# A change to a kernel

A Trainium2 kernel in raw Bass. Each change is traced through the code before it is run; then its result is given, and at the end why.

## The inputs

From the reference program:

~~~python
kernel_name = 'mk_adaln_d1_jaxref_r4_bd6188'
_drawn_inputs = setup_inputs
def setup_inputs(seed: int=0):
    np.random.seed(seed)
    _w = jnp.asarray
    def _L0_attn_setup():
        import jax, jax.numpy as jnp
        import numpy as np
        D_MODEL = 256
        N_HEADS = 16
        SEQ_LEN = 512
        BATCH = 4
        D_HEAD = D_MODEL // N_HEADS
        key = jax.random.key(seed)
        ks = jax.random.split(key, 5)
        s = 1.0 / np.sqrt(D_MODEL)
        x = jax.random.normal(ks[0], (BATCH, SEQ_LEN, D_MODEL), dtype=jnp.float32)
        W_qkv = jax.random.uniform(ks[1], (3 * D_MODEL, D_MODEL), jnp.float32, -s, s)
        b_qkv = jax.random.uniform(ks[2], (3 * D_MODEL,), jnp.float32, -s, s)
        W_o = jax.random.uniform(ks[3], (D_MODEL, D_MODEL), jnp.float32, -s, s)
        b_o = jax.random.uniform(ks[4], (D_MODEL,), jnp.float32, -s, s)
        return {'x': x, 'W_qkv': W_qkv, 'b_qkv': b_qkv, 'W_o': W_o, 'b_o': b_o}
    _L0_attn_in = _L0_attn_setup()
    def _L0_ffn_setup():
        import jax, jax.numpy as jnp
        import numpy as np
        D_MODEL, D_FF, N_EXPERTS, TOP_K = (256, 512, 8, 2)
        B, S = (2, 512)
        key = jax.random.key(seed)
        k1, k2, k3, k4 = jax.random.split(key, 4)
        scale = 0.02
        return {'x': jax.random.normal(k1, (B, S, D_MODEL), dtype=jnp.float32), 'gate_w': jax.random.normal(k2, (D_MODEL, N_EXPERTS), dtype=jnp.float32) * scale, 'w1': jax.random.normal(k3, (N_EXPERTS, D_MODEL, D_FF), dtype=jnp.float32) * scale, 'w2': jax.random.normal(k4, (N_EXPERTS, D_FF, D_MODEL), dtype=jnp.float32) * scale}
    _L0_ffn_in = _L0_ffn_setup()
    _L0_c = _w((lambda *s: np.random.randn(*s).astype(np.float32) * 0.05)(4, 256))
    _L0_wmod = _w((lambda *s: np.random.randn(*s).astype(np.float32) * 0.05)(256, 6 * 256) * 256 ** (-0.5))
    _d = {'L0_attn_x': _L0_attn_in['x'], 'L0_attn_W_qkv': _L0_attn_in['W_qkv'], 'L0_attn_b_qkv': _L0_attn_in['b_qkv'], 'L0_attn_W_o': _L0_attn_in['W_o'], 'L0_attn_b_o': _L0_attn_in['b_o'], 'L0_ffn_gate_w': _L0_ffn_in['gate_w'], 'L0_ffn_w1': _L0_ffn_in['w1'], 'L0_ffn_w2': _L0_ffn_in['w2'], 'L0_c': _L0_c, 'L0_wmod': _L0_wmod}
    _x0 = _d['L0_attn_x']
    _d['L0_attn_x'] = jax.random.normal(jax.random.fold_in(jax.random.key(seed), 1), (4, 1024, 256), dtype=_x0.dtype)
    del _x0
    return _d
def setup_inputs(seed=0):
    import zlib
    import numpy as np
    out = dict(_drawn_inputs(seed))
    spreads = {}
    factors = {'L0_attn_W_qkv': 7.467,
     'L0_attn_b_qkv': 8.0,
     'L0_attn_W_o': 5.903,
     'L0_attn_b_o': 21.513,
     'L0_ffn_gate_w': 4.912,
     'L0_ffn_w1': 4.274,
     'L0_ffn_w2': 4.233,
     'L0_c': 3.062,
     'L0_wmod': 3.011}
    for name, (base, spread) in spreads.items():
        noise = np.random.default_rng([zlib.crc32(name.encode()), seed]).standard_normal(out[name].shape)
        drawn = base * np.exp(spread * noise) if base else spread * noise
        out[name] = jnp.asarray(drawn.astype(out[name].dtype))
    for name, factor in factors.items():
        out[name] = (out[name] * factor).astype(out[name].dtype)
    return out
~~~

## The kernel

This version passes the check below. Parts that the changes do not touch are left out, as marked.

~~~python
from contextlib import ExitStack
import concourse.bass as bass
from concourse import mybir
F32 = mybir.dt.float32
FR = mybir.dt.float32r
BF16 = mybir.dt.bfloat16
I32 = mybir.dt.int32
U32 = mybir.dt.uint32
ACT = mybir.ActivationFunctionType
ALU = mybir.AluOpType
AX = mybir.AxisListType
B, T, D, H = 4, 1024, 256, 16
NT = T // 128
E, FF = 8, 512
NG = 4 * B
NEG = -1.0e30
EPS = 1e-5
NW = 24
LAG = 3
SLOTS = 5
SEGS = ((0, 3), (3, 4))
NTILES = tuple(((b1 - b0) * T * 2 + E * 127) // 128 for b0, b1 in SEGS)
TILES = [(s, i) for s in range(len(SEGS)) for i in range(NTILES[s])]
NF = len(TILES)
ZEROS = [(i, a, min(a + 6, n)) for i, n in enumerate(NTILES) for a in range(0, n, 6)]
SPLIT_A, SPLIT_B = (6, 7, 0, 1, 2), (3, 4, 5)
MAXES = []
for _f in range(2):
    for _h in range(4):
        for _q in range(4 * _f, 4 * _f + 4):
            if _f:
                MAXES += [(_h, _q, 0, 4, False), (_h, _q, 4, _q + 1, True)]
            else:
                MAXES.append((_h, _q, 0, _q + 1, True))
NM0 = sum(q < 4 for _, q, *_ in MAXES)
LEAD = 22
AHEAD = 10
SCORES = [(f, j, p) for f in range(2) for j in range(4 * f + 4) for p in range(2)]
ROWS = [(which, n, part) for which, parts in enumerate(((0, 0, 0, 1, 1, 2), (0, 1, 2, 0, 1, 0)))
        for part in range(3) for n in range(6) if parts[n] == part]
def slot_of(g):
    return (g - (NG - 3)) % 3
def is_cut(n):
    f, j, _ = SCORES[n]
    return j >= 4 * f
def schedule():
    order, at, now = [], {}, [0]
    def run(parts):
        for n, (delay, step) in enumerate(parts):
            if delay and n:
                at.setdefault(now[0] + delay, []).insert(0, [(0, step)] + parts[n + 1:])
                return
            order.append(step)
    def place(w, k, parts):
        at.setdefault(NW * w + k, []).append(parts)
    def stats(b):
        return ([(min(n, 1), ("stat", b, n)) for n in range(NT)]
                + [(1, ("rstd", 1, b, n, 2)) for n in range(3)])
    def stats0(half):
        return ([(0, ("stat", 0, 4 * half + n)) for n in range(4)]
                + [(0, ("rstd", 1, 0, n, half)) for n in range(3)])
    def ln2(b, wait=3, pace=1):
        parts, d = [], 0
        for n in range(NT):
            parts.append((d, ("stat2", b, n)))
            d = 1 if n % pace == pace - 1 else 0
        parts += [(d, ("rstd", 2, b, 0, 2)), (1, ("rstd", 2, b, 1, 2)), (1, ("rstd", 2, b, 2, 2)), (0, ("x2", b))]
        return parts + [(1 if tp else wait, ("h2", b, tp)) for tp in range(4)]
    def recip(u, wait=11):
        return [(0, ("lsum", u)), (wait, ("recip", u)), (1, ("lrec", u)), (1, ("lrep", u))]
    def logits(b, tp):
        return [(0, ("lgt", b, tp)), (1, ("lg", b, tp))]
    def route(s):
        return [(min(n, 1), ("route", s, n)) for n in range(8)]
    def gather(s, n):
        return [(0, ("gat", s, n)), (2, ("comb", s, n)), (1, ("out_st", s, n))]
    def one(*step):
        return [(0, step)]
    nm, nw = len(MAXES), NW
    place(-3, 0, one("mod"))
    for half in range(2):
        place(-3, 0, stats0(half))
    for half in range(2):
        place(-3, 1, [(0, ("norm", 0, half)), (0, ("tr", 0, 0, half)), (0, ("tr", 0, 1, half))])
        for which in range(2):
            place(-3, 1, [(0, ("qk", 0, which, half)), (0, ("qk_hi", 0, which, half)), (0, ("qk_lo", 0, which, half))])
    place(-3, 1, one("sd", 0))
    for tp in range(4):
        place(-3, 2 + tp, one("v", 0, tp))
    for b in range(B):
        w = 4 * b - 3
        if b:
# ... lines 93 to 95 left out
            for tp in range(4):
                place(w + 1, 2 + 2 * tp, one("v", b, tp))
        if b:
            place(w - 1, 4, stats(b))
        for tp in range(4):
            place(max(3, w + 1), (8, 16, 12, 12)[b] + 2 * tp, one("bias", b, tp))
    for u in range(2 * B):
        for n in range(4 if u else 0):
            which, half = n // 2, n % 2
            place(2 * u - 3, 11 + 2 * n, [(0, ("qk", u, which, half)), (1, ("qk_hi", u, which, half)), (2, ("qk_lo", u, which, half))])
        if u:
            place(2 * u - 3, 23, one("sd", u))
        if u < 2 * B - 1:
            place(2 * u + 2, LAG + 2, recip(u, 8))
            place(2 * u + 2, 18, one("div", u))
    place(0, 5, one("mod2"))
    place(0, 9, one("gates"))
    place(0, 13, one("bvo"))
    for z in range(len(ZEROS)):
        place(z // 8, 2 * (z % 8), one("zero", z))
    for b in range(B - 1):
        for tp, k in enumerate((18, 20, 21, 23)):
            place(4 * b + 4, k, one("out", b, tp))
    for b in range(B - 2):
        place(4 * b + 7, 10, ln2(b))
        for tp in range(4):
            place(4 * b + 8, 4 + 2 * tp, logits(b, tp))
    place(NG - 3, 1, ln2(B - 2, 4, 4))
    for tp in range(4):
        place(NG - 3, 11 + 2 * tp, logits(B - 2, tp))
    place(NG - 3, 20, route(0))
    for n in range(3 * NT):
        place(NG - 2, min(n + 3, nw + 1), one("scat", 0, n))
    for i in range(4):
        place(NG - 3, 4 + 4 * i, one("wload", 0, i))
        place(NG - 1, 2 + 3 * i, one("wload", 1, i))
    for g in range(NG):
        place(g - 2, 2 if g else 0, one("rep", g))
        for f, k in enumerate((nw - LEAD + NM0 // 2, nw - LEAD + nw)):
            place(g - 1, k, [(0, ("cmax", g, f)), (2, ("crow", g, f))])
        if g < NG - 1:
            place(g + 1, LAG + 1, one("od", g))
        for n, (f, j, p) in enumerate(SCORES):
            if p == 1:
                place(g, n + LAG - (AHEAD if (g, f) == (0, 0) else 0), one("pv", g, f, j))
    for t in range(-3 * nw, NG * nw + LAG + 1):
        now[0] = t
        w, k = divmod(t, nw)
        fill = []
        if 0 <= (t + LEAD) // nw < NG:
            g, m = divmod(t + LEAD, nw)
            fill = [("max", g, 2 * m), ("max", g, 2 * m + 1)]
        score = (w, k) if 0 <= w < NG and t >= 8 else (0, t + AHEAD) if 0 <= t + AHEAD < 8 else None
        if score:
            order.append(("score", *score, 0))
        if fill:
            order.append(fill[0])
        if score:
            order.append(("score", *score, 1))
        order += fill[1:]
        while at.get(t):
# ... lines 157 to 163 left out
    def place(k, parts):
        at.setdefault(k, []).append(parts)
    place(0, recip(2 * B - 1, 2))
    place(6, one("div", 2 * B - 1))
    for tp in range(4):
        place(8 + tp, one("out", B - 1, tp))
    place(13, ln2(B - 1, 1, 4))
    for tp in range(4):
# ... lines 172 to 207 left out
def seg_tiles(s):
    return (SEGS[s][1] - SEGS[s][0]) * NT
SIGNALS = {
    "mod": {"px": 1, "mod": 2},
    "mod2": {"px": 1, "mod2": 6},
    "gates": {"px": 1, "gt": 1, "gd": 16, "gb": 16 * B},
# ... lines 214 to 222 left out
    "sd": {"sd0": 32, "sd1": 32, "sd2": 32},
    "rep": {"cz": lambda g: int(g >= 3), **{f"rep{i}": (lambda g, i=i: 192 * (slot_of(g) == i)) for i in range(3)}},
    "max": {"m": 1, "mx": 1},
    "cmax": {"cp": lambda g, f: 5 + f},
    "crow": {"px": 1, "ct": 1, "cd": 16, "crow0": lambda g, f: 16 * (f == 0), "crow1": lambda g, f: 16 * (f == 1)},
    "score": {"st": 1, "exp": 1},
    "pv": {"pv": 1, "os": lambda g, f, j: int(j == 4 * f + 3)},
    "od": {"od0": lambda g: 80 * (g % 2 == 0), "od1": lambda g: 80 * (g % 2)},
# ... lines 231 to 245 left out
    "scat": {"scat0": lambda s, n: 32 * (s == 0), "scat1": lambda s, n: 32 * (s == 1)},
    "zero": {"zero": 16},
    "wload": {"w0": lambda i, n: 16 * (i == 0), "w1": lambda i, n: 16 * (i == 1)},
    "split": {"sp_a": lambda i, n: 3, "sp_d": lambda i, n: (2, 5)[n], "sp_p": lambda i, n: (0, 3)[n]},
# ... lines 250 to 252 left out
    "turnh": {"ft": 1, "hhi": 1, "hlo": 1},
    "down": {"fy": 1, "yo": 1},
    "ystore": {f"ys{i}": (lambda t, i=i: 16 * (t % 4 == i)) for i in range(4)},
    "gat": {**{f"yg{i}": (lambda s, n, i=i: 32 * (n % 3 == i)) for i in range(3)},
            **{f"xr{i}": (lambda s, n, i=i: 16 * (n % 3 == i)) for i in range(3)}},
    "comb": {"comb": 4},
    "out_st": {f"o{i}": (lambda s, n, i=i: 16 * (n % 3 == i)) for i in range(3)},
}
FIRST = {"c0": 16, "gbb": 16 * B, "wm0": 16, "wm1": 16, "ld_xa": 16, "ld_x0": 16, "ld_x1": 16, "ld_x2": 16, "ld_x3": 16, "ld_w": 16, "ld_bq": 16, "ld_o": 48, "ld_gw": 16,
         "ld_io": 16, "const": 18, "cs": 1, "po0": 1}
PX_READER = {"mod": ("mod", 1), "mod2": ("mod2", 1), "gates": ("gt", 1), "tr": ("hT", 1), "v": ("v", 1), "qk": ("sf", 1),
             "crow": ("ct", 1), "bvo": ("bvo", 1), "out": ("oa", 1), "lgt": ("h2t", 1), "lg": ("lg", 1), "route": ("route", 1)}
EARLY = {("tr", 0, 0, 0): 0, ("tr", 0, 1, 0): 1, ("qk", 0, 0, 0): 3, ("qk", 0, 1, 0): 4, ("tr", 0, 0, 1): 2, ("tr", 0, 1, 1): 5,
         ("qk", 0, 0, 1): 6, ("qk", 0, 1, 1): 0, ("v", 0, 0): 3, ("v", 0, 1): 4, ("v", 0, 2): 5, ("v", 0, 3): 6}
XN_LAST = {"tr": "px", "gates": "gd", "out": "om", "lg": "px"}
class Signal:
    def __init__(self, sem):
        self.sem, self.n, self.before, self.after = sem, 0, {}, {}
class Lane:
    def __init__(self, eng):
        self.eng, self.seen = eng, {}
    def wait_ge(self, sig, value):
        if value > self.seen.get(sig, 0):
            self.eng.wait_ge(sig.sem, value)
            self.seen[sig] = value
def adaln_block(nc, x, wqkvT, b_qk, b_v, woT, b_o, gate_w, w1, w2, cT, wmod, iota, out):
    ctx = ExitStack()
    def sb(name, shape, dt=F32, c=None):
        return (c or ctx).enter_context(nc.sbuf_tensor(name, shape, dt))
    def ps(name, shape, c=None):
        return (c or ctx).enter_context(nc.psum_tensor(name, shape, F32))
    with ctx:
        ident = sb("ident", [128, 128])
        identb = sb("identb", [128, 128], BF16)
        MT = sb("MT", [128, 128], BF16)
        XB = sb("XB", [128, NT, D])
        G3 = sb("G3", [128, B, 3, D])
        SBB, CBB, GA = [G3[:, :, i, :] for i in range(3)]
        MOD = sb("MOD", [128, 12, B])
        MS = sb("MS", [128, 4, B])
        LG = sb("LG", [128, B * NT, E])
        V8 = sb("V8", [128, B * NT, 8])
        I8 = sb("I8", [128, B * NT, 8], U32)
        IF = sb("IF", [128, B * NT, 2])
        TW = sb("TW", [128, 2, B * NT])
        OH = sb("OH", [128, 2, B * NT, E], BF16)
        OM = sb("OM", [128, B * NT, E], BF16)
        CC = sb("CC", [128, 25, E])
        TI = sb("TI", [128, E], I32)
        TC = sb("TC", [128, E + 1])
        TF = sb("TF", [128, E])
        DS = sb("DS", [128, 2, B * NT], U32)
        TQ = sb("TQ", [1, 64])
        TE = sb("TE", [1, len(SEGS), 64], I32)
        IO = sb("IO", [128, 64])
        LOW = sb("LOW", [128, 128], BF16)
        ONE = sb("ONE", [128, 128], BF16)
        XN = sb("XN", [128, 4, D])
        H2 = XN[:, 0:2, :].rearrange("p a (k n) -> p (a k) n", k=2)
        BNS = sb("BNS", [128, 2, 6])
        MV = sb("MV", [128, B * NT, 2])
        RS = sb("RS", [128, B * NT])
        RT = sb("RT", [128, B * NT])
        VE = sb("VE", [128, B * NT])
        GW = sb("GW", [128, 2, E])
        att = ExitStack()
        XA = sb("XA", [128, (B - 1) * NT, D], F32, att)
        hT = sb("hT", [128, 2, T], F32, att)
        W = sb("W", [128, 2, 768], F32, att)
        SF = sb("SF", [128, 2, 512], F32, att)
        V = [sb("V0", [128, NT, H, 17], F32, att)]
        SP = sb("SP", [128, 3, 2, T], BF16, att)
        QK = sb("QK", [128, 3, 4, 2, T], BF16, att)
        PR = sb("PR", [128, SLOTS, 2, 512], F32, att)
        V.append(sb("V1", [128, NT, H, 17], F32, att))
        MK = sb("MK", [128, 512], BF16, att)
        OS = sb("OS", [128, 2, T], F32, att)
        JK = sb("JK", [128, 2, 512], BF16, att)
        MXA = sb("MXA", [128, 2, 4, 8], F32, att)
        MXF = sb("MXF", [128, 2, 4, 4], F32, att)
        CR = sb("CR", [128, 4, 4], F32, att)
        CP = sb("CP", [128, 3, 4, 4], BF16, att)
        CT = sb("CT", [48, 2, 128], BF16, att)
        BO = sb("BO", [128, D], F32, att)
        OP = sb("OP", [128, 2, T], F32, att)
        LP = sb("LP", [128, T], F32, att)
        LC = LP[:, 0:64]
        BVB = LP[:, 0:256].rearrange("p (c n) -> p c n", c=2)
        WO = sb("WO", [128, 2, D], F32, att)
        BQ = sb("BQ", [128, 4], F32, att)
        BV = sb("BV", [128, 2], F32, att)
        CS = sb("CS", [128, 2, B], F32, att)
        TM = sb("TM", [128, 2, D], F32, att)
        GBO = TM[:, 0, :]
# ... lines 347 to 350 left out
        XL = sb("XL", [128, 3, D], F32, ffn)
        XT = sb("XT", [128, 2, 2, 2, 128], FR, ffn)
        HS = sb("HS", [128, 2, FF], F32, ffn)
        HT = sb("HT", [128, 2, 2, 4, 128], FR, ffn)
        YO = sb("YO", [128, 4, D], F32, ffn)
# ... lines 356 to 360 left out
        YG = sb("YG", [128, 3, 2, D], F32, ffn)
        XR = sb("XR", [128, 3, D], F32, ffn)
        AC = sb("AC", [128, 3, D], F32, ffn)
        GB = sb("GB", [128, B, D], F32, ffn)
        ffn.close()
        LOWS, HIGHS = (W1L, W2L), (W1H, W2H)
        PX = ps("PX", [128, 512])
        pat = ExitStack()
        PS = [ps(f"PS{i}", [128, 512], pat) for i in range(3)]
        PM = [ps(f"PM{i}", [128, 512], pat) for i in range(3)]
        PO = ps("PO", [128, 512], pat)
        pat.close()
        pff = ExitStack()
        PXT = ps("PXT", [128, 4, 128], pff)
        PH = [ps(f"PH{i}", [128, 512], pff) for i in range(2)]
        PHT = [ps(f"PHT{i}", [128, 4, 128], pff) for i in range(2)]
        PY = [ps(f"PY{i}", [128, 512], pff) for i in range(2)]
        pff.close()
        CD = nc.dram_tensor("CD", [NG, 2, 48, 128], BF16).ap()
        SD = nc.dram_tensor("SD", [2 * B, 3, 2, 128, T], BF16).ap()
        LD = nc.dram_tensor("LD", [2 * B, 8, T], F32).ap()
        GD = nc.dram_tensor("GD", [32, 128], F32).ap()
        X2 = nc.dram_tensor("X2", [B, T, D], F32).ap()
        XS = [nc.dram_tensor(f"XS{i}", [128 * n, D], F32).ap() for i, n in enumerate(NTILES)]
        YS = [nc.dram_tensor(f"YS{i}", [128 * n, D], F32).ap() for i, n in enumerate(NTILES)]
        LR = nc.dram_tensor("LR", [2 * B, 8, T], F32).ap()
        order = schedule()
        names = dict.fromkeys(n for by in (FIRST, *SIGNALS.values()) for n in by)
        S = {n: Signal(ctx.enter_context(nc.semaphore(f"s_{n}"))) for n in names}
# ... lines 390 to 412 left out
        def after(name, *step):
            return S[name], S[name].after[step]
        def px_free(lane, step):
            if px_before[step] is not None:
                name, add = PX_READER[px_before[step][0]]
                lane.wait_ge(S[name], S[name].before[px_before[step]] + add)
        def xn_free(lane, step):
            if xn_before[step] is not None:
                name = XN_LAST[xn_before[step][0]]
                lane.wait_ge(*after(name, *xn_before[step]))
        def bank(step):
            return (*PM, *PS, PX)[EARLY.get(step, 6)]
        def bank_free(lane, i):
            name, add = PX_READER[px_seen[i][0]]
            lane.wait_ge(S[name], S[name].before[px_seen[i]] + add)
        def sub_done(lane, key, stage):
            lane.wait_ge(*after("sub_d" if key[0] == 0 else "sub_p", stage, *key))
        def sd_done(lane, u, part):
            lane.wait_ge(*after(f"sd{part}", "sd", u))
        def xt(n0, n1):
            return XA[:, n0:n1, :] if n0 < (B - 1) * NT else XB[:, n0 - (B - 1) * NT:n1 - (B - 1) * NT, :]
        def x2_tiles(b):
            return X2[b].rearrange("(t p) d -> p t d", p=128)
        def store_wait(lane, s):
            last = {}
            for t, (seg, _) in enumerate(TILES):
                if seg == s:
                    last[t % 4] = t
            for y, t in last.items():
                lane.wait_ge(*after(f"ys{y}", "ystore", t))
        def od_wait(lane, g):
            lane.wait_ge(*after(f"od{g % 2}", "od", g))
        def sync_program(eng):
# ... lines 446 to 455 left out
            for b in range(1, B):
                eng.dma_start(xt(b * NT, (b + 1) * NT),
                              x[b].rearrange("(t p) d -> p t d", p=128)).then_inc(S[f"ld_x{b}"].sem, 16)
            eng.dma_start(GW[:, :, :], gate_w.rearrange("(k p) n -> p k n", p=128)).then_inc(S["ld_gw"].sem, 16)
            eng.dma_start(IO[:, :], iota.partition_broadcast(128)).then_inc(S["ld_io"].sem, 16)
            for step in order:
                kind, *a = step
                if kind == "zero":
                    i, a0, a1 = ZEROS[a[0]]
                    sp.wait_ge(S["const"], 18)
                    eng.dma_start(XS[i][128 * a0:128 * a1, :].rearrange("(a p) n -> p a n", p=128),
                                  TM[:, 0:1, :].broadcast_to([128, a1 - a0, D])).then_inc(S["zero"].sem, 16)
                elif kind == "gates":
                    sp.wait_ge(*after("gt", "gates"))
                    eng.dma_start(GD, XN[0:32, 0, 0:128]).then_inc(S["gd"].sem, 16)
                    sp.wait_ge(*after("gd", "gates"))
                    for b in range(B):
                        eng.dma_start(G3[:, b, :, :].rearrange("p t (k n) -> p t k n", k=2),
                                      GD.rearrange("(t k b) n -> b t k n", k=2, b=B)[b, 0:3].partition_broadcast(128)
                                      ).then_inc(S["gb"].sem, 16)
                elif kind == "rep":
                    g = a[0]
                    r, u, r0 = slot_of(g), g // 2, 64 * (g % 2)
                    if g >= 3:
                        sp.wait_ge(*after("st", "score", g - 3, len(SCORES) - 1, 1))
                    for which, n, part in ROWS[0:6 if g == 0 else 12]:
                        sd_done(sp, u, part)
                        eng.dma_start(QK[16 * n:16 * n + 16, r, :, which, :],
                                      SD[u, part, which, r0:r0 + 64, :].rearrange("(h r) t -> r h t", r=16)
                                      ).then_inc(S[f"rep{r}"].sem, 16)
                elif kind == "sd":
                    u = a[0]
# ... lines 488 to 495 left out
                elif kind == "crow":
# ... lines 497 to 500 left out
                    sp.wait_ge(*after("m", "max", g, (NM0, len(MAXES))[f] - 1))
                    eng.dma_start(QK[96:99, slot_of(g), :, 0, 512 * f:512 * f + 512],
                                  CD[g, f].rearrange("(s h q) n -> s h (q n)", s=3, h=4)).then_inc(S[f"crow{f}"].sem, 16)
                elif kind == "od":
# ... lines 505 to 537 left out
                elif kind == "wload":
# ... lines 539 to 545 left out
                    else:
                        sp.wait_ge(*after("st", "score", NG - 2, len(SCORES) - 1, 1))
                    dst, src = (W1L, w1) if i == 0 else (W2L, w2)
                    eng.dma_start(dst[:, 2 * n:2 * n + 2, :, :].bitcast(F32),
# ... lines 550 to 583 left out
        def gpsimd_program(eng):
            po = Lane(eng)
            const = S["const"].sem
            done = {n: 0 for n in ("const", "sub_p", "cz", "gbo", "div_p", "om", "bias", "h2", "sp_p")}
            newest = []
            def turn(name):
                if newest:
                    po.wait_ge(S[newest[0]], done[newest[0]])
                done[name] += 1
                newest[:] = [name]
            turn("const")
            eng.memset(ident[:, :], 0.0).then_inc(const, 1)
            turn("const")
            eng.affine_select(out=ident[:, :], in_=ident[:, :], compare_op=ALU.not_equal, fill=1.0, base=0,
                              pattern=[[-1, 128]], channel_multiplier=1).then_inc(const, 1)
            turn("const")
            eng.memset(MK[:, :], 0.0).then_inc(const, 1)
            turn("const")
            eng.affine_select(out=MK[:, 384:512], in_=MK[:, 384:512], compare_op=ALU.is_ge, fill=NEG, base=0,
                              pattern=[[-1, 128]], channel_multiplier=1).then_inc(const, 1)
            turn("const")
            eng.memset(identb[:, :], 0.0).then_inc(const, 1)
            turn("const")
            eng.affine_select(out=identb[:, :], in_=identb[:, :], compare_op=ALU.not_equal, fill=1.0, base=0,
                              pattern=[[-1, 128]], channel_multiplier=1).then_inc(const, 1)
            turn("const")
            eng.memset(MT[:, :], 0.0).then_inc(const, 1)
            turn("const")
            eng.affine_select(out=MT[:, :], in_=MT[:, :], compare_op=ALU.is_ge, fill=NEG, base=0,
                              pattern=[[1, 128]], channel_multiplier=-1).then_inc(const, 1)
            for v in V:
                turn("const")
                eng.memset(v[:, :, :, 16:17], 1.0).then_inc(const, 1)
            turn("const")
            eng.memset(QK[96:128, :, :, 0, :], 0.0).then_inc(const, 1)
            for i in range(3):
                turn("const")
                eng.memset(QK[96:128, i, :, 1, :], -1.0).then_inc(const, 1)
            turn("const")
            eng.memset(ONE[:, :], 1.0).then_inc(const, 1)
            turn("const")
            eng.memset(LOW[:, :], 1.0).then_inc(const, 1)
            turn("const")
            eng.affine_select(out=LOW[:, :], in_=LOW[:, :], compare_op=ALU.is_ge, fill=0.0, base=-1,
                              pattern=[[1, 128]], channel_multiplier=-1).then_inc(const, 1)
            turn("const")
            eng.memset(TM[:, :, :], 0.0).then_inc(const, 1)
            for step in order:
                kind, *a = step
                if kind == "qk_hi" and a[0] > 0:
                    u, which, half = a
                    q = SF[:, ring_sf[u, which, half] % 2, :]
                    po.wait_ge(*after("hi", *step))
                    turn("sub_p")
                    eng.tensor_tensor(q, q, SP[:, 0, which, half * 512:(half + 1) * 512], ALU.subtract).then_inc(S["sub_p"].sem, 1)
                elif kind == "qk_lo" and a[0] > 0:
                    u, which, half = a
                    sl = slice(half * 512, (half + 1) * 512)
                    po.wait_ge(*after("mid", *step))
                    turn("sub_p")
                    eng.tensor_tensor(SP[:, 2, which, sl], SF[:, ring_sf[u, which, half] % 2, :], SP[:, 1, which, sl],
                                      ALU.subtract).then_inc(S["sub_p"].sem, 1)
                elif kind == "rep" and a[0] >= 3:
                    g = a[0]
                    po.wait_ge(*after("st", "score", g - 3, len(SCORES) - 1, 1))
                    turn("cz")
                    eng.memset(QK[96:128, slot_of(g), :, 0, :], 0.0).then_inc(S["cz"].sem, 1)
                elif kind == "div" and a[0] != 6:
                    u = a[0]
                    po.wait_ge(*after("lrep", "lrep", u))
                    turn("div_p")
                    eng.tensor_tensor(OP[:, u % 2, :], OP[:, u % 2, :], LP[:, :], ALU.mult).then_inc(S["div_p"].sem, 1)
                elif kind == "out":
                    b, tp = a
                    buf = (XN[:, 2:4, :], TM[:, :, :])[tp % 2]
                    po.wait_ge(*after("oa", *step))
                    turn("om")
                    eng.tensor_tensor(buf, buf, GA[:, b:b + 1, :].broadcast_to([128, 2, D]), ALU.mult).then_inc(S["om"].sem, 1)
                    xs = xt(b * NT + 2 * tp, b * NT + 2 * tp + 2)
                    po.wait_ge(S["om"], S["om"].before[step] + 1)
                    po.wait_ge(*after("bias", "bias", b, 3))
                    turn("om")
                    eng.tensor_tensor(xs, xs, buf, ALU.add).then_inc(S["om"].sem, 1)
                elif kind == "bias":
                    b, tp = a
                    xs = xt(b * NT + 2 * tp, b * NT + 2 * tp + 2)
                    if tp == 0:
                        po.wait_ge(*after("gb", "gates"))
                        po.wait_ge(*after("bvo", "bvo"))
                        po.wait_ge(S["zero"], S["zero"].n)
                        turn("gbo")
                        eng.tensor_tensor(GBO, GA[:, b, :], BO[:, :], ALU.mult).then_inc(S["gbo"].sem, 1)
# ... lines 676 to 687 left out
                elif kind == "scat":
                    s, n = a
                    po.wait_ge(*after("route", "route", s, 5))
                    po.wait_ge(S["zero"], S["zero"].n)
                    po.wait_ge(*after("h2", "h2", n // NT, n % NT // 2))
                    for k in range(2):
                        eng.indirect_dma_start(
                            XS[s], bass.IndirectOffsetOnAxis(ap=DS[:, k, n:n + 1], axis=0), xt(n, n + 1)[:, 0, :], None,
                            bounds_check=128 * NTILES[s] - 1, oob_is_err=True).then_inc(S[f"scat{s}"].sem, 16)
                elif kind == "split" and a[1] == 1:
                    i = a[0]
# ... lines 699 to 704 left out
                elif kind == "gat":
# ... lines 706 to 711 left out
                    for k in range(2):
                        eng.indirect_dma_start(
                            YG[:, r, k, :], None, YS[s], bass.IndirectOffsetOnAxis(ap=DS[:, k, n:n + 1], axis=0),
                            bounds_check=128 * NTILES[s] - 1, oob_is_err=True).then_inc(S[f"yg{r}"].sem, 16)
        def scalar_program(eng):
            ac = Lane(eng)
# ... lines 718 to 720 left out
            ac.wait_ge(S["c0"], 16)
            eng.activation(CS[:, :, :], CS[:, :, :], ACT.Silu).then_inc(S["cs"].sem, 1)
            for step in order:
                kind, *a = step
# ... lines 725 to 735 left out
                elif kind == "tr":
                    b, k, half = a
                    ac.wait_ge(*after("px", *step))
                    ac.wait_ge(*after("mod", "mod"))
                    eng.activation(hT[:, k, half * 512:(half + 1) * 512], bank(step)[:, :], ACT.Identity, bias=MOD[:, k, b:b + 1],
                                   scale=MOD[:, 2 + k, b:b + 1]).then_inc(S["hT"].sem, 1)
# ... lines 742 to 764 left out
                elif kind == "rep" and a[0] == 0:
                    for which, n, part in ROWS[6:12]:
                        sd_done(ac, 0, part)
                        eng.dma_start(QK[16 * n:16 * n + 16, slot_of(0), :, which, :],
                                      SD[0, part, which, 0:64, :].rearrange("(h r) t -> r h t", r=16)
                                      ).then_inc(S[f"rep{slot_of(0)}"].sem, 16)
                elif kind == "score":
                    g, n, i = a
                    f, j, pair = SCORES[n]
                    c0, m = 128 * max(0, j - 4 * f), ring_s[step]
                    slot = m // 2 % SLOTS
                    ac.wait_ge(*after("st", *step))
                    if m // 2 >= SLOTS:
                        ac.wait_ge(S["pv"], (m // 2 - SLOTS) // 2 + 1)
# ... lines 779 to 786 left out
                elif kind == "out":
# ... lines 788 to 790 left out
                    if tp % 2:
                        ac.wait_ge(S["zero"], S["zero"].n)
                        ac.wait_ge(*after("bias", "bias", min(b + 1, B - 1), 3))
                        if b > 0:
# ... lines 795 to 844 left out
        def vector_program(eng):
            dv = Lane(eng)
            def newton(ve, rs, rt, c):
                eng.tensor_tensor(rt, rs, rs, ALU.mult).then_inc(S["rstd"].sem, 1)
                dv.wait_ge(S["rstd"], c + 1)
                eng.tensor_tensor(rt, rt, ve, ALU.mult).then_inc(S["rstd"].sem, 1)
                dv.wait_ge(S["rstd"], c + 2)
                eng.tensor_scalar(rt, rt, -0.5, 1.5, ALU.mult, ALU.add).then_inc(S["rstd"].sem, 1)
                dv.wait_ge(S["rstd"], c + 3)
                eng.tensor_tensor(rs, rs, rt, ALU.mult).then_inc(S["rstd"].sem, 1)
                dv.wait_ge(S["rstd"], c + 4)
            eng.memset(PO[:, :], 0.0).then_inc(S["po0"].sem, 1)
            for step in order:
                kind, *a = step
                if kind == "mod":
                    dv.wait_ge(*after("px", *step))
                    eng.tensor_copy(MOD[:, 0:4, :].rearrange("p a b -> p (a b)"), PX[:, 0:4 * B]).then_inc(S["mod"].sem, 1)
                    dv.wait_ge(S["mod"], 1)
                    eng.tensor_scalar(MOD[:, 2:4, :], MOD[:, 2:4, :], 1.0, None, ALU.add).then_inc(S["mod"].sem, 1)
                elif kind == "mod2":
                    mod2, G, sgn = S["mod2"], MOD[:, 8:12, :], MS[:, :, :]
# ... lines 866 to 888 left out
                elif kind == "rstd":
                    turn, b, n, h = a
                    sl, c = slice(b * NT + 4 * (h == 1), (b + 1) * NT - 4 * (h == 0)), S["rstd"].before[step]
                    ve, rs, rt = VE[:, sl], RS[:, sl], RT[:, sl]
                    if n == 0:
                        dv.wait_ge(*after("stat", "stat" if turn == 1 else "stat2", b, 3 if h == 0 else NT - 1))
                        eng.tensor_scalar(ve, MV[:, sl, 1], EPS, None, ALU.add).then_inc(S["rstd"].sem, 1)
                        dv.wait_ge(S["rstd"], c + 1)
# ... lines 897 to 926 left out
                elif kind == "bvo":
                    dv.wait_ge(S["ld_o"], 48)
                    dv.wait_ge(*after("px", "mod"))
                    for c in range(2):
                        eng.tensor_copy(BVB[:, c, :], BV[:, c:c + 1].broadcast_to([128, 128])).then_inc(S["bvb"].sem, 1)
                    dv.wait_ge(*after("px", *step))
                    eng.tensor_tensor(BO[:, :], PX[:, 0:D], BO[:, :], ALU.add).then_inc(S["bvo"].sem, 1)
                elif kind == "max":
# ... lines 935 to 947 left out
                    else:
                        eng.tensor_reduce(MXF[:, mb, h, qt - 4:qt - 3], PM[m % 3][:, 0:w], AX.X, ALU.max).then_inc(S["mx"].sem, 1)
                elif kind == "cmax":
                    g, f = a
# ... lines 952 to 987 left out
                elif kind == "route":
# ... lines 989 to 1000 left out
                    elif part == 2:
                        eng.tensor_copy(IF[:, sl, :], I8[:, sl, 0:2]).then_inc(rt.sem, 1)
                        dv.wait_ge(rt, c + 1)
                        dv.wait_ge(S["ld_io"], 16)
                        for k in range(2):
                            eng.tensor_tensor(OH[:, k, sl, :], IO[:, 0:E].unsqueeze(1).broadcast_to([128, nt, E]),
# ... lines 1007 to 1104 left out
        def tensor_program(eng):
            pe = Lane(eng)
            expert = {}
            def expert_of(t):
                s, i = TILES[t]
                pe.wait_ge(*after("route", "route", s, 6))
                return eng.value_load(TE[0:1, s, i:i + 1], min_val=0, max_val=E - 1)
            def products(out_, stat, high, low, v, n):
                for j, (part, wt) in enumerate(((0, high), (0, low), (1, high))):
                    for c in range(n):
                        last = eng.matmul(out_, stat[:, part, c, :], wt[:, bass.ds(v, 1), c, :].rearrange("p a n -> p (a n)"),
                                          start=(j == 0 and c == 0), stop=(j == 2 and c == n - 1))
                return last
            def mod_columns(WM, cols):
                for i, col in enumerate(cols):
                    for k in range(2):
                        last = eng.matmul(PX[:, i * B:(i + 1) * B], WM[:, k, col:col + 128], CS[:, k, :], start=(k == 0),
                                          stop=(k == 1))
                return last
            for step in order:
                kind, *a = step
                if kind == "mod":
                    pe.wait_ge(S["cs"], 1)
                    pe.wait_ge(S["wm0"], 16)
                    mod_columns(WM0, (0, 128, 256, 384)).then_inc(S["px"].sem, 1)
                elif kind == "mod2":
                    pe.wait_ge(S["wm1"], 16)
                    px_free(pe, step)
                    mod_columns(WM1, (256, 384, 512, 640, 0, 128, 768, 896)).then_inc(S["px"].sem, 1)
# ... lines 1134 to 1157 left out
                elif kind == "qk":
# ... lines 1159 to 1162 left out
                    px_free(pe, step)
                    eng.matmul(bank(step)[:, :], W[:, 0, col:col + 128], hT[:, 0, half * 512:(half + 1) * 512], start=True, stop=False)
                    eng.matmul(bank(step)[:, :], W[:, 1, col:col + 128], hT[:, 1, half * 512:(half + 1) * 512], start=False,
                               stop=True).then_inc(S["px"].sem, 1)
                elif kind == "max":
                    g, n = a
                    h, qt, k0, k1, _ = MAXES[n]
                    m, r = ring_m[step], slot_of(g)
                    pe.wait_ge(*after(f"rep{r}", "rep", g))
                    pe.wait_ge(S["const"], 14)
                    if g >= 3:
                        pe.wait_ge(*after("cz", "rep", g))
                    if m >= 3:
                        pe.wait_ge(S["mx"], m - 2)
                    else:
                        bank_free(pe, m)
                    eng.matmul(PM[m % 3][:, 0:128 * (k1 - k0)], QK[:, r, h, 0, qt * 128:(qt + 1) * 128],
                               QK[:, r, h, 1, k0 * 128:k1 * 128], start=True, stop=True).then_inc(S["m"].sem, 1)
                elif kind == "crow":
                    px_free(pe, step)
                    pe.wait_ge(*after("cp", "cmax", *a))
                    eng.transpose(PX[:, :].bitcast(BF16)[0:48, 0:128], CP[:, :, :, :].rearrange("p s h q -> p (s h q)"),
                                  identb[:, :]).then_inc(S["px"].sem, 1)
                elif kind == "bvo":
                    pe.wait_ge(*after("bvb", "bvo"))
                    px_free(pe, step)
                    eng.matmul(PX[:, 0:D], BVB[:, 0, :], WO[:, 0, :], start=True, stop=False)
                    eng.matmul(PX[:, 0:D], BVB[:, 1, :], WO[:, 1, :], start=False, stop=True).then_inc(S["px"].sem, 1)
                elif kind == "score":
                    g, n, i = a
                    f, j, pair = SCORES[n]
# ... lines 1194 to 1197 left out
                    else:
                        bank_free(pe, 3 + m)
                    last = eng.matmul(PS[m % 3][:, c0:512], QK[:, r, h, 1, j * 128:(j + 1) * 128],
                                      QK[:, r, h, 0, 512 * f + c0:512 * f + 512], start=True, stop=True)
                    if is_cut(n):
                        pe.wait_ge(S["const"], 8)
                        last = eng.matmul(PS[m % 3][:, c0:c0 + 128], identb[:, :], MT[:, :], start=False, stop=True,
                                          skip_group_check=True)
                    last.then_inc(S["st"].sem, 1)
                elif kind == "pv":
                    g, f, j = a
                    c0 = 128 * max(0, j - 4 * f)
                    n = SCORES.index((f, j, 1))
                    m = ring_s["score", g, n, 1] // 2
                    pe.wait_ge(*after("exp", "score", g, n, 1))
                    pe.wait_ge(*after("v", "v", g // 4, j // 2))
                    if j == 0 and (g, f) != (0, 0):
                        pe.wait_ge(S["os"], S["os"].before[step])
                    elif j == 0:
                        pe.wait_ge(S["po0"], 1)
                    for i in range(4):
                        last = eng.matmul(PO[32 * i:32 * i + 17, c0:512], V[g // 4 % 2][:, j, 4 * (g % 4) + i, :],
                                          PR[:, (m - 1 + i // 2) % SLOTS, i % 2, c0:512], start=(j == 0), stop=(j == 4 * f + 3),
                                          skip_group_check=True)
                    last.then_inc(S["pv"].sem, 1)
                elif kind == "out":
                    b, tp = a
                    for u in (2 * b, 2 * b + 1):
                        pe.wait_ge(*after("div_d" if u == 6 else "div_p", "div", u))
                    px_free(pe, step)
# ... lines 1228 to 1246 left out
                    for i in range(4):
                        last = eng.matmul(PX[:, (i // 2) * E:(i // 2 + 1) * E], H2[:, i, :], GW[:, i % 2, :],
                                          start=(i % 2 == 0), stop=(i % 2 == 1))
                    last.then_inc(S["px"].sem, 1)
                elif kind == "route" and a[1] == 3:
                    s = a[0]
                    n0, nt = SEGS[s][0] * NT, seg_tiles(s)
                    om, end = OM[:, n0:n0 + nt, :].rearrange("p a n -> p (a n)"), (nt + 1) * E
                    pe.wait_ge(*after("route", "route", s, 2))
                    pe.wait_ge(S["const"], 17)
                    px_free(pe, step)
                    for i in range(nt):
                        eng.matmul(PX[:, nt * E:end], ONE[:, :], om[:, i * E:(i + 1) * E], start=(i == 0), stop=(i == nt - 1))
                    for i in range(nt):
                        last = eng.matmul(PX[:, i * E:nt * E], ONE[:, :] if i else LOW[:, :], om[:, 0:(nt - i) * E],
                                          start=(i == 0), stop=(i == nt - 1), skip_group_check=True)
                    last.then_inc(S["px"].sem, 1)
                elif kind == "turnx":
                    t = a[0]
# ... lines 1266 to 1268 left out
                    else:
                        pe.wait_ge(*after("os", "pv", NG - 1, 1, 7))
                        pe.wait_ge(*after("exp", "score", NG - 1, len(SCORES) - 1, 1))
                        pe.wait_ge(*after("mx", "max", NG - 1, len(MAXES) - 1))
                    eng.transpose(PXT[:, 0, :], XL[:, t % 3, 0:128], ident[:, :])
# ... lines 1274 to 1305 left out
        def _(eng):
            sync_program(eng)
        @block.gpsimd
        def _(eng):
            gpsimd_program(eng)
        @block.scalar
        def _(eng):
            scalar_program(eng)
        @block.vector
        def _(eng):
            vector_program(eng)
        @block.tensor
        def _(eng):
            tensor_program(eng)
def kernel(**inputs):
# ... lines 1321 to 1340 left out
    for name, a in src.items():
        a = np.ascontiguousarray(a)
        arrays[f"in_{name}"] = a
        args.append(nc.dram_tensor(f"in_{name}", a.shape, mb.dt.from_np(a.dtype), kind="ExternalInput").ap())
    args.append(nc.dram_tensor("out_0", (4, 1024, 256), mb.dt.float32, kind="ExternalOutput").ap())
# ... lines 1346 to 1349 left out
~~~

## The check

Each version is built for the chip and then run in the instruction-level simulator with its race detector on. The run must end, and the outputs must be finite and agree with the reference within bounds. A version can fail by a data race, a semaphore race, a deadlock, NaN or inf, wrong values, a read of memory that it has not written, or a refusal by the build. The simulator fills memory that was never written with NaN and refuses most reads of bytes that still belong to an earlier tile.

## Change 1, to the kernel above

~~~diff
--- before.py
+++ after.py
@@ -17,6 +17,7 @@
 EPS = 1e-5
 NW = 24
 LAG = 3
+WARM = 16
 SLOTS = 5
 SEGS = ((0, 3), (3, 4))
 NTILES = tuple(((b1 - b0) * T * 2 + E * 127) // 128 for b0, b1 in SEGS)
@@ -33,8 +34,8 @@
             else:
                 MAXES.append((_h, _q, 0, _q + 1, True))
 NM0 = sum(q < 4 for _, q, *_ in MAXES)
-LEAD = 22
-AHEAD = 10
+LEAD = 26
+AHEAD = 14
 SCORES = [(f, j, p) for f in range(2) for j in range(4 * f + 4) for p in range(2)]
 ROWS = [(which, n, part) for which, parts in enumerate(((0, 0, 0, 1, 1, 2), (0, 1, 2, 0, 1, 0)))
         for part in range(3) for n in range(6) if parts[n] == part]
@@ -77,9 +78,8 @@
     def one(*step):
         return [(0, step)]
     nm, nw = len(MAXES), NW
-    place(-3, 0, one("mod"))
     for half in range(2):
-        place(-3, 0, stats0(half))
+        place(-3, 0, stats0(half) + [(0, ("mod",))] * (half == 0))
     for half in range(2):
         place(-3, 1, [(0, ("norm", 0, half)), (0, ("tr", 0, 0, half)), (0, ("tr", 0, 1, half))])
         for which in range(2):
@@ -112,7 +112,7 @@
     place(0, 9, one("gates"))
     place(0, 13, one("bvo"))
     for z in range(len(ZEROS)):
-        place(z // 8, 2 * (z % 8), one("zero", z))
+        place(z // 5, 2 + 4 * (z % 5), one("zero", z))
     for b in range(B - 1):
         for tp, k in enumerate((18, 20, 21, 23)):
             place(4 * b + 4, k, one("out", b, tp))
@@ -130,7 +130,7 @@
         place(NG - 3, 4 + 4 * i, one("wload", 0, i))
         place(NG - 1, 2 + 3 * i, one("wload", 1, i))
     for g in range(NG):
-        place(g - 2, 2 if g else 0, one("rep", g))
+        place(g - 2, 10 if g > 1 else 0, one("rep", g))
         for f, k in enumerate((nw - LEAD + NM0 // 2, nw - LEAD + nw)):
             place(g - 1, k, [(0, ("cmax", g, f)), (2, ("crow", g, f))])
         if g < NG - 1:
@@ -259,7 +259,7 @@
     "out_st": {f"o{i}": (lambda s, n, i=i: 16 * (n % 3 == i)) for i in range(3)},
 }
 FIRST = {"c0": 16, "gbb": 16 * B, "wm0": 16, "wm1": 16, "ld_xa": 16, "ld_x0": 16, "ld_x1": 16, "ld_x2": 16, "ld_x3": 16, "ld_w": 16, "ld_bq": 16, "ld_o": 48, "ld_gw": 16,
-         "ld_io": 16, "const": 18, "cs": 1, "po0": 1}
+         "ld_io": 16, "const": 14, "qk0": 6, "cs": 1, "po0": 1}
 PX_READER = {"mod": ("mod", 1), "mod2": ("mod2", 1), "gates": ("gt", 1), "tr": ("hT", 1), "v": ("v", 1), "qk": ("sf", 1),
              "crow": ("ct", 1), "bvo": ("bvo", 1), "out": ("oa", 1), "lgt": ("h2t", 1), "lg": ("lg", 1), "route": ("route", 1)}
 EARLY = {("tr", 0, 0, 0): 0, ("tr", 0, 1, 0): 1, ("qk", 0, 0, 0): 3, ("qk", 0, 1, 0): 4, ("tr", 0, 0, 1): 2, ("tr", 0, 1, 1): 5,
@@ -462,7 +462,8 @@
                 kind, *a = step
                 if kind == "zero":
                     i, a0, a1 = ZEROS[a[0]]
-                    sp.wait_ge(S["const"], 18)
+                    sp.wait_ge(S["const"], 14)
+                    sp.wait_ge(*after("st", "score", a[0] // 5, 2 + 4 * (a[0] % 5), 1))
                     eng.dma_start(XS[i][128 * a0:128 * a1, :].rearrange("(a p) n -> p a n", p=128),
                                   TM[:, 0:1, :].broadcast_to([128, a1 - a0, D])).then_inc(S["zero"].sem, 16)
                 elif kind == "gates":
@@ -614,11 +615,6 @@
             for v in V:
                 turn("const")
                 eng.memset(v[:, :, :, 16:17], 1.0).then_inc(const, 1)
-            turn("const")
-            eng.memset(QK[96:128, :, :, 0, :], 0.0).then_inc(const, 1)
-            for i in range(3):
-                turn("const")
-                eng.memset(QK[96:128, i, :, 1, :], -1.0).then_inc(const, 1)
             turn("const")
             eng.memset(ONE[:, :], 1.0).then_inc(const, 1)
             turn("const")
@@ -853,6 +849,9 @@
                 dv.wait_ge(S["rstd"], c + 3)
                 eng.tensor_tensor(rs, rs, rt, ALU.mult).then_inc(S["rstd"].sem, 1)
                 dv.wait_ge(S["rstd"], c + 4)
+            for r in range(3):
+                eng.memset(QK[96:128, r, :, 0, :], 0.0).then_inc(S["qk0"].sem, 1)
+                eng.memset(QK[96:128, r, :, 1, :], -1.0).then_inc(S["qk0"].sem, 1)
             eng.memset(PO[:, :], 0.0).then_inc(S["po0"].sem, 1)
             for step in order:
                 kind, *a = step
@@ -1121,6 +1120,9 @@
                         last = eng.matmul(PX[:, i * B:(i + 1) * B], WM[:, k, col:col + 128], CS[:, k, :], start=(k == 0),
                                           stop=(k == 1))
                 return last
+            pe.wait_ge(S["const"], 6)
+            for n in range(WARM):
+                eng.matmul(PM[2][:, :], identb[:, :], MK[:, :], start=True, stop=True)
             for step in order:
                 kind, *a = step
                 if kind == "mod":
@@ -1169,7 +1171,7 @@
                     h, qt, k0, k1, _ = MAXES[n]
                     m, r = ring_m[step], slot_of(g)
                     pe.wait_ge(*after(f"rep{r}", "rep", g))
-                    pe.wait_ge(S["const"], 14)
+                    pe.wait_ge(S["qk0"], 6)
                     if g >= 3:
                         pe.wait_ge(*after("cz", "rep", g))
                     if m >= 3:
@@ -1253,7 +1255,7 @@
                     n0, nt = SEGS[s][0] * NT, seg_tiles(s)
                     om, end = OM[:, n0:n0 + nt, :].rearrange("p a n -> p (a n)"), (nt + 1) * E
                     pe.wait_ge(*after("route", "route", s, 2))
-                    pe.wait_ge(S["const"], 17)
+                    pe.wait_ge(S["const"], 13)
                     px_free(pe, step)
                     for i in range(nt):
                         eng.matmul(PX[:, nt * E:end], ONE[:, :], om[:, i * E:(i + 1) * E], start=(i == 0), stop=(i == nt - 1))
~~~

### Trace

1. Hunks in order.
 - `WARM = 16` is new; `LEAD` goes 22→26 and `AHEAD` 10→14, moving `max`, `cmax`, `crow`, the first scores and the first `pv`.
 - `mod` moves behind `stats0(0)`.
 - `zero` moves to `z // 5, 2 + 4 * (z % 5)`.
 - `rep` moves to k=10 for g>1 and k=0 for g=1.
 - `FIRST`: `const` 18→14, new semaphore `qk0` with total 6.
 - The sync `zero` branch waits on `const` 14 and on a `st` value.
 - GpSimd loses four QK memsets; VectorE gains six, incrementing `qk0`.
 - PE gains 16 matmuls into PM[2]; `max` waits on `qk0` 6; `route` waits on `const` 13.

2. Recount of `const`. ident takes 1-2, MK 3-4, identb 5-6, MT 7-8, the two V memsets 9-10, ONE 11, LOW memset 12, LOW select 13, TM 14. The route wait of 13 covers ONE and LOW. The zero wait of 14 covers TM. The score wait of 8 covers MT. `turn("const")` makes each instruction wait for the one before it, so each value names a fixed set. Consistent.

3. The QK constants. Old: one memset over three slots at `which` 0 and three memsets at `which` 1. New: `for r in range(3)`, two memsets each, six increments on `qk0`, regions disjoint. Partitions 96:128 start on a quadrant, and bf16 into SBUF is legal for VectorE. Who reads first? `max` for g=0, behind `pe.wait_ge(S["qk0"], 6)`. Scores read the same rows, but PE issues the first max(0,·) before score(0,·), so the wait already stands ahead of them.
 Other writers: `rep` writes `16 * n` with n≤5, so partitions 0..95 only. `crow` writes 96:99 after a wait on `m` of a `max` that itself came after `qk0`. The `cz` memset on GpSimd (g≥3) waits on `st` of g-3, also after `qk0`. All are ordered transitively.

4. Warm matmuls. `pe.wait_ge(S["const"], 6)` is reached only once MK and identb are complete. Shapes: identb [128,128] stationary, MK [128,512] moving, one full fp32 bank out, which is legal. Each has `start=True, stop=True`. MK holds -1e30 and zeros, so the products are finite.
 PM[2] is next written for ("tr",0,0,1), EARLY bank 2. Does anything touch it in between from another engine? That writer is also PE, and the Trainium skill states that matmuls start and complete in program order, so PSUM writes land in issue order. ACT reads the bank only after `after("px", *step)`. VectorE's early PO memset is in another bank. No collision.

5. `mod` after `stats0(0)`. PE has no earlier step than `mod` in this order, so `px` still begins with `mod`. VectorE does four stats and three rstd steps first; none needs MOD. `tr` waits on `after("mod", "mod")` and lies later. Values of `rstd` come from `before[step]`, which follows the order. The stat bodies are left out, but their signals come from the same order.

6. LEAD by hand. There are 16+32=48 MAXES, two per tick, with NM0=16. Group g fills t=24g-26..24g-3. `cmax` f=0: k=24-26+8=6, t=24g-18, just after its last max at 24g-19. `crow` f=0 is at 24g-16. `cmax` f=1: k=22, t=24g-2; crow at 24g.
 For g=0: max from -26, crow0 at -16, scores n=0..7 at t=-14..-7, crow1 at 0, score n=8 at t=8. Every crow precedes its scores. For g=1: max from -2, crow0 at 8, scores from 24, crow1 at 24, with f=1 scores from 32. For g=15: max from 334, crow1 at 360, inside the loop.
 Does max(g+1), starting at 24g-2, overtake cmax(g,1) at the same tick? The old start, 24g+2, also equalled the old cmax tick, so the MXA/MXF order is unchanged, and the `mb` dimension has two halves. CP sequence is still cmax, crow, cmax, crow.

7. Can `rep` come too late for the earlier `max`? g=0: -48 before -26. g=1: -24 before -2. g=2: t=10, max from 22, and sd(1) at t=-1. General: rep at 24(g-2)+10, max at 24(g-2)+22. Slot reuse: score(g-3) ends at 24(g-2)-1, and both the DMA and `cz` wait for it. sd(u) is at 24(2u-2)-1, before the rep. No wait points forward in the order.

8. AHEAD and pv. `pv` j=0..3 of (0,0) go to -10, -8, -6, -4, each three ticks behind its second score, as before. Banks PM/PS were last used by EARLY steps around -72..-67, and `bank_free` covers the first three uses. V of batch 0 lies in the same early window.

9. `zero`. NTILES=(55,23) gives 10+4=14 pieces. First: z=0 at t=2, waits on score(0,2), issued at t=-12. z=2 at t=10 waits on score(0,10), appended at that tick before the placed steps. Last: z=13 at (2,14), score(2,14) likewise. Could sync block PE? score(0,10) needs crow1 at t=0, which is earlier on sync; score(1,2) at t=26 needs crow0 at 8. No cycle.
 TM must stay zero meanwhile. Its first writer is `GBO`, at window 3, k=8, after `po.wait_ge(S["zero"], S["zero"].n)`=224. `out` starts at window 4, and its ACT branch for odd tp waits on the same total. `scat` waits on it too. All lie after (2,14), so no early wait starves.

10. Tail. rep(15) moves to window 13, k=10, amid the `wload(0,·)` steps. It reads SD in DRAM and writes slot 2 after score(12). The `wload` waits for weight half 0 are partly left out, so nothing is concluded from them. The printed wait on score(NG-2) is unaffected. gpsimd_program, sync_program, scalar_program and kernel are partly left out; no printed line there keeps an old `const` number.

11. Weighing. The riskiest new access is the VectorE memset of QK rows 96:128 now off the `const` chain; `pe.wait_ge(S["qk0"], 6)` closes it, and crow and cz inherit it. The next is `zero` waiting on scores, closed by order positions. No fault was found in the printed lines, so the forecast is a pass, with some doubt left for hidden waits that depend on placement.

Verdict before the run: it passes the check (chance of passing: 85 in 100).

### Result

The version failed with a data race.

~~~text
RaceCondition: Single-core race (core 0)
READ(V0) without proper synchronization with prior op WRITE(V0) which is Pool instruction #14, but this READ is only synchronized with Pool instructions through #13.
Prior Instruction I-1306 :  PL Memset wait:S[s_const]>=8 out=[dt.float32@V0_set+16:[[2176, 128], [17, 128]]] mode=Const constant=1065353216  update:S[s_const]++1
Current Instruction I-9428 :  PE Matmult wait:S[s_po0]>=1 out=[dt.float32@PO_set:[[512, 17], [1, 512]]] in=[dt.float32@PR_set:[[5120, 128], [1, 512]], dt.float32@V0_set:[[2176, 128], [1, 17]]] start_tensor_calc=True stop_tensor_calc=False tile_size=(128, 32) tile_position=(0, 0) 
~~~

## Trying a fix

The message sets the read of V0 by a PE `Matmult`, a `pv` product, against the Pool `Memset` that fills column 16 with ones. That memset waits for `s_const` 8, so its own increment is count 9; V1's is count 10. PE has waited only for 6 before the warm matmuls and 8 in the cut scores, which ends at MT. That matches "through #13". Before the change, `pe.wait_ge(S["const"], 14)` in `max` covered both V memsets as well as QK. Its replacement by `pe.wait_ge(S["qk0"], 6)` dropped them, and `po0` and `v` name other writes. A repair can make PE see count 10 before any `pv`. The `pv` branch is the printed reader of V0 and V1, so a wait there covers both and leaves `max` free of the Pool chain.

~~~diff
--- before.py
+++ after.py
@@ -1213,4 +1213,5 @@
                     m = ring_s["score", g, n, 1] // 2
                     pe.wait_ge(*after("exp", "score", g, n, 1))
+                    pe.wait_ge(S["const"], 10)
                     pe.wait_ge(*after("v", "v", g // 4, j // 2))
                     if j == 0 and (g, f) != (0, 0):
~~~

Count 10 is reached only after both V memsets, because `turn("const")` chains them, and the later increments 11 to 14 are ordered after the ones counted. The Pool constants wait for nothing from PE, so no deadlock arises. Printed PE readers of ident, identb, MT, ONE and LOW remain covered by 6, 8 and 13. The remaining risk is a left-out reader that leaned on the old wait, or a placement fault hidden behind this one; a pass is likely. Chance of passing: 86 in 100.

The patched version passed the check.

The pass confirms that the missing order was PE against the V memsets; the patched version was not run on a chip. It cures the fault and keeps all of the change. The first `pv` reads V0 and needs only 9, so 10 adds V1's memset before V1 is used. "leaves `max` free of the Pool chain" is false: `pe.wait_ge(S["const"], 6)` stands before every `max`. The wait could also stand beside `po0`.

## Why change 1 failed

The deciding rule, from the Trainium skill's architecture page, is that engines synchronize only through semaphores and that unsynced access to the same memory is a real hazard. Before the change, `pe.wait_ge(S["const"], 14)` in `max` stood ahead of every `pv` and so ordered PE behind the ones columns as well. A chip lacks the order too; whether the memset would ever be late there was not run.

The trace in hindsight. Step 2 went wrong. It listed "the two V memsets 9-10" and then checked only the numbers that survive in printed waits: 13, 14 and 8. It closed with "Consistent" without asking which wait covers 9 and 10 for their reader. Step 3 examined the replaced wait only for QK rows, as if `const` 14 in `max` protected nothing else.

Step 8 looked at `pv` but settled V with "V of batch 0 lies in the same early window". That speaks of the `v` steps, not of column 16, which GpSimd writes. Position in a schedule also does not order two engines.

The printed `pv` branch would have shown the gap: it waits on `exp`, `v` and `po0` (or `os`), with no `const`. Some PE lines ahead of it are left out; that none of them supplies the order rests on the message, which has this read synchronized only through Pool instruction #13.

Step 11's "No fault was found in the printed lines" falls with these.

To carry over. When a wait on a chained counter is removed or moved to another semaphore, list every increment up to the old value and find, for each access that relied on it, on that engine or on one ordered behind it, the order that still covers it.
